# A change to a kernel

A Trainium2 kernel in raw Bass. Each change is traced through the code before it is run; then its result is given, and at the end why.

## The inputs

From the reference program:

~~~python
kernel_name = 'mk_xattn_seq_d4_seqx_r8_dd26f0'
~~~

The reference program's inputs, by name, type and shape:

~~~text
x: float32 [16, 64, 128]
ctx_1024: float32 [16, 64, 128]
itok_BxS_0_255: int32 [16, 64]
mask_BxS2_bf1: bool [16, 64]
L0_xattn_sa_in_w: float32 [384, 128]
L0_xattn_sa_in_b: float32 [384]
L0_xattn_sa_out_w: float32 [128, 128]
L0_xattn_sa_out_b: float32 [128]
L0_xattn_ca_q_w: float32 [128, 128]
L0_xattn_ca_q_b: float32 [128]
L0_xattn_ca_k_w: float32 [128, 128]
L0_xattn_ca_k_b: float32 [128]
L0_xattn_ca_v_w: float32 [128, 128]
L0_xattn_ca_v_b: float32 [128]
L0_xattn_ca_o_w: float32 [128, 128]
L0_xattn_ca_o_b: float32 [128]
L0_xattn_ffn_w1: float32 [512, 128]
L0_xattn_ffn_b1: float32 [512]
L0_xattn_ffn_w2: float32 [128, 512]
L0_xattn_ffn_b2: float32 [128]
L0_xattn_ln1_g: float32 [128]
L0_xattn_ln1_b: float32 [128]
L0_xattn_ln2_g: float32 [128]
L0_xattn_ln2_b: float32 [128]
L0_xattn_ln3_g: float32 [128]
L0_xattn_ln3_b: float32 [128]
L1_xattn_W_state: float32 [128, 128]
L1_xattn_b_state: float32 [128]
L1_xattn_W_token: float32 [128, 128]
L1_xattn_b_token: float32 [128]
L1_xattn_W_out: float32 [128, 128]
L1_xattn_b_out: float32 [128]
L1_xattn_W_upd: float32 [256, 128]
L1_xattn_b_upd: float32 [128]
L1_xattn_ln_gamma: float32 [128]
L1_xattn_ln_beta: float32 [128]
L2_xattn_Wq: float32 [128, 128]
L2_xattn_bq: float32 [128]
L2_xattn_Wk: float32 [128, 128]
L2_xattn_bk: float32 [128]
L2_xattn_Wv: float32 [128, 128]
L2_xattn_bv: float32 [128]
L2_xattn_W1: float32 [512, 128]
L2_xattn_b1: float32 [512]
L2_xattn_W2: float32 [128, 512]
L2_xattn_b2: float32 [128]
L2_xattn_ln_g: float32 [128]
L2_xattn_ln_b: float32 [128]
L3_xattn_gamma_q: float32 [128]
L3_xattn_gamma_kv: float32 [128]
L3_xattn_Wq: float32 [128, 128]
L3_xattn_Wk: float32 [128, 128]
L3_xattn_Wv: float32 [128, 128]
L3_xattn_Wo: float32 [128, 128]
~~~

## The kernel

This version passes the check below. Parts that the changes do not touch are left out, as marked.

~~~python
import concourse.bass as bass
from concourse import mybir
from contextlib import ExitStack
B, T, D, H, DH = 16, 64, 128, 16, 8
TOK = B * T
G = 4
GB = B // G
GT = GB * T
NJ = GT // 128
SP_ = H // 2
TERMS = 6
Q_PART = (0, 0, 0, 1, 1, 2)
K_PART = (0, 1, 2, 0, 1, 0)
R_TERMS = TERMS * 16
R_MASK = R_TERMS + 2
R_ALL = R_MASK + 4
STRIDE = 4
K16 = T // STRIDE
F_CHUNKS = 4
EPS = 1e-5
EPS_RMS = 1.1920929e-07
EPS_DEN = 1e-6
SCALE = DH ** -0.5
BIG = 1e30
KEY_BIG = 3e38
CST = 397
MATS = ["ident", "center", "sa_q", "sa_k", "sa_v",
        "ca_q", "ca_k", "ca_v", "l1_q", "l1_k", "l1_v", "sa_o", "ca_o", "l1_updT", "l1_updsT", "l1_outT",
        "l2_q", "l2_k", "l2_v", "l3_q", "l3_k", "l3_v", "l3_o",
        "f_w1_0", "f_w1_1", "f_w1_2", "f_w1_3", "f_w2_0", "f_w2_1", "f_w2_2", "f_w2_3",
        "g_w1_0", "g_w1_1", "g_w1_2", "g_w1_3", "g_w2_0", "g_w2_1", "g_w2_2", "g_w2_3"]
FIRST_MATS = 5
NEXT_MATS = 23
COLS = ["sa_qb", "sa_kb", "ca_qb", "ca_kb", "l1_qb", "l1_kb", "l2_qb", "l2_kb",
# ... lines 35 to 37 left out
ATT = ["sa", "ca", "l1", "l2", "l3"]
S_UNITS = {"sa": NJ * 2, "ca": 1, "l1": NJ * 2, "l2": NJ * 2, "l3": 0}
T_UNITS = {"sa": GB, "ca": 1, "l1": GB, "l2": GB, "l3": GB}
P_SLOTS = 4
STACK = {"sa": 0, "l1": 1, "l2": 0, "l3": 1}
V_BASE = {"sa": 0, "ca": 1, "l1": 0, "l2": 2, "l3": 0}
VALUES = {"sa": 0, "ca": 1, "l1": 0, "l2": 1, "l3": 0}
V_BEFORE = {"l1": "sa", "l3": "l1"}
WC_OF = {"sa": 0, "ca": 1, "l1_upd": 2, "l1_res": 3, "f": 4, "l1": 8}
ROW_OF = {"sa": 0, "ca": 1, "f": 2, "l1": 3, "l2": 4}
X_OF = {"x0": 0, "x1": 1, "x2": 0, "x3": 1, "x4": 0, "x5": 1, "x6": 0}
X_FROM = {"x1": "sa", "x2": "ca", "x3": "f", "x4": "l1", "x5": "l2"}
X_IN = {"sa": "x0", "ca": "x1", "f": "x2", "l1": "x3", "l2": "x4", "g": "x5", "l3": "x6"}
X_OUT = {"sa": "x1", "ca": "x2", "f": "x3", "l1": "x4", "l2": "x5"}
OWN = {"q": ["q_parts"], "m": ["m_row"], "av": ["divide"], "flip": ["attT"], "z": ["scale"], "flip_x": ["ln"],
       "h": ["gelu"], "y": ["x6"], "ms": ["floor"], "out": ["fin"]}
TURNS = {"s": ["max"], "k": ["k_parts"], "v": ["v_even", "v_odd"], "ctx_rows": ["ctx_normed"],
         "weights": ["weights_kept"]}
def timetable():
    jobs, tail = {}, {}
    def add(engine, cost, step, name="", g=0, i=0, after=()):
        jobs[step, name, g, i] = (engine, cost, [k if len(k) == 4 else k + (0,) * (4 - len(k)) for k in after])
        return (step, name, g, i)
# ... lines 61 to 64 left out
    def load(name):
        return ("load", name, 0, 0)
# ... lines 67 to 136 left out
    for g in groups:
        k = load("x")
        def attention(name, k):
# ... lines 140 to 164 left out
            for i in range(T_UNITS[name]):
                t = add("pe", {"ca": 1.7, "l2": .7, "l3": .7}.get(name, .45), "t", name, g, i, after=stacked)
                p = add("act", .5, "exp", name, g, i, after=[t] + ([band, cms] if name == "sa" else []))
                if name == "l3":
                    p = add("dve", .6, "square", name, g, i, after=[p])
                avs.append(add("pe", .9, "av", name, g, i, after=[p, ("v_even", name, g)]
                               + ([("v_odd", name, g)] if name != "ca" else []) + (avs[-1:] or floored)))
            k = add("dve", .6, "divide", name, g, after=avs)
            k = add("pe", .45, "flip", name, g, after=[k])
            return add("act", .3, "attT", name, g, after=[k])
        def norm(name, k):
            k = add("pe", 2.6 if name == "f" else 1.3, "z", name, g, after=[k, ("weights_kept", "", 0, 1), ("weights_kept", "", 0, 3)])
            k = add("act", .4, "var", name, g, after=[k])
            k = add("pool", .4, "rstd", name, g, after=[k])
            k = add("dve", .35, "scale", name, g, after=[k])
            k = add("pe", .45, "flip_x", name, g, after=[k])
            return add("act", .5, "ln", name, g, after=[k] + ([("k", "ca", 0)] if name == "sa" else []))
        def hidden(name, k):
            for i in range(2):
                h = add("pe", .9, "h", name, g, i, after=[k])
                k = add("act", .8, "gelu", name, g, i, after=[h] + (
                    [("k_low", "l2", gg) for gg in groups] + [("ctx_normed", "", gg) for gg in groups]
                    + [("kc_rows", ""), ("k_rows", "", 0, 1)] if name == "f" else [("k_low", "l3", g)]))
            return k
# ... lines 189 to 201 left out
    for k, (_, _, after) in jobs.items():
        for x in after:
            users.setdefault(x, []).append(k)
    def way(k):
        if k not in tail:
            tail[k] = jobs[k][1] + HOP + max([way(u) for u in users.get(k, [])], default=0)
        return tail[k]
# ... lines 209 to 211 left out
    while waiting:
# ... lines 213 to 240 left out
        engine, cost, _ = jobs[k]
# ... lines 242 to 247 left out
        ready.remove(k)
        ready |= {u for u in users.get(k, []) if u in waiting and all(x in end for x in jobs[u][2])}
        if k[0] in TURNS:
            turns.append(k)
# ... lines 252 to 254 left out
HOP, DMA_HOP, LEAD, TABLE_LOAD = .2, 2., 10., 1.3
ORDER = timetable()
SEEN = {}
NTH = {}
for k_ in ORDER:
    SEEN[k_[0]] = NTH[k_] = SEEN.get(k_[0], 0) + 1
TURN = [k_ for k_ in ORDER if k_[0] in TURNS]
T_ORDER = [k_ for k_ in ORDER if k_[0] == "t"]
L3_ORDER = [k_ for k_ in T_ORDER if k_[1] == "l3"]
def nth(step, name="", g=0, i=0):
    return NTH[step, name, g, i]
def nth_all(step, name=""):
    return max(n for k, n in NTH.items() if k[:2] == (step, name))
def nth_of_layer(step, name, g, i=0):
    return sum(k[:2] == (step, name) and n <= NTH[step, name, g, i] for k, n in NTH.items())
def readers(key):
    return [(r, NTH[(r,) + key[1:]]) for r in {**OWN, **TURNS}[key[0]] if (r,) + key[1:] in NTH]
def own_before(step, name, g, i=0):
    mine = [k for k in ORDER if k[0] in OWN and k[2] == g and not (k[0] == "av" and k[3])]
    n = mine.index((step, name, g, i))
    if not n:
        return []
    k = mine[n - 1]
    return readers(k) if k[0] != "av" else [("divide", NTH["divide", k[1], g, 0])]
def turn(step, name, g, i=0):
    n = TURN.index((step, name, g, i))
    return n % 2, (readers(TURN[n - 2]) if n >= 2 else [])
def build(nc, a, out):
    F, BF = mybir.dt.float32, mybir.dt.bfloat16
    ALU, ACT, AX = mybir.AluOpType, mybir.ActivationFunctionType, mybir.AxisListType
    ctx = ExitStack()
    with ctx:
        def sb(name, shape, dt=F):
            return ctx.enter_context(nc.sbuf_tensor(f"{name}_sb", shape, dt))
        sems = {}
        def sem(name):
            if name not in sems:
                sems[name] = ctx.enter_context(nc.semaphore(name))
            return sems[name]
        W = sb("W", [128, len(MATS), 128])
        V = sb("V", [128, len(COLS)])
        def mat(n):
            return W[:, MATS.index(n), :]
        def col(n):
            return V[:, COLS.index(n):COLS.index(n) + 1]
# ... lines 300 to 302 left out
        k_full = hid[:, 0, :].rearrange("p (g n) -> p g n", g=G)
        k_rest = hid[:, 1, :].rearrange("p (g n) -> p g n", g=G)
# ... lines 305 to 307 left out
        q_rest = sb("q_rest", [128, G, GT])
        q_part = sb("q_part", [128, 3, G, GT], BF)
        kc_part = sb("kc_part", [128, 3, B * K16], BF)
        k_part = sb("k_part", [128, 3, TOK], BF)
        attT = q_full
        att = q_rest[:, :, :].rearrange("p g (j d) -> p g j d", j=NJ)
        fin = q_full
        q_stack = sb("q_stack", [128, G, SP_, GT], BF)
        k_stack = [sb(f"k_stack{i}", [128, SP_, 2, TOK], BF) for i in range(2)]
        kc_stack = sb("kc_stack", [128, SP_, 2, K16 * B], BF)
# ... lines 318 to 320 left out
        probs = sb("probs", [128, P_SLOTS, SP_ * T])
# ... lines 322 to 326 left out
        m_col = sb("m_col", [128, G, NJ, SP_, 2])
        m_part = sb("m_part", [128, G, NJ, 2, 2, SP_], BF)
        m_row = sb("m_row", [32, G, GT], BF)
        rden = sb("rden", [128, G, NJ, H])
        var = sb("var", [128, G, NJ])
        vare = sb("vare", [128, G, NJ])
        rstd = sb("rstd", [128, G, NJ])
        half = sb("half", [128, 8])
        WC = sb("WC", [128, 9, 128])
        rows = sb("rows", [1, 5, 128])
        ones_row = sb("ones_row", [1, 128])
        ones_col = sb("ones_col", [128, 1])
# ... lines 339 to 347 left out
        cms = sb("cms", [128, B // 2])
        cmse = sb("cmse", [128, B // 2])
        crs = sb("crs", [128, B // 2])
        floor = sb("floor", [128, G, NJ])
        bank = [ctx.enter_context(nc.psum_tensor(f"bank{g}", [128, 512], F)) for g in range(G)]
        s_bank = [ctx.enter_context(nc.psum_tensor(f"s_bank{i}", [128, 512], F)) for i in range(2)]
        t_bank = [ctx.enter_context(nc.psum_tensor(f"t_bank{i}", [128, 512], F)) for i in range(2)]
        def X(x):
            return x_buf[X_OF[x]]
        def tok(g):
            return slice(g * GT, (g + 1) * GT)
        def keys(stack, rows_, s, b):
            return stack[0:rows_, s, :, :].rearrange("p e n -> p (e n)").rearrange("p (x b) -> p x b", b=B)[:, :, b]
        def stacked_k(eng, name):
            n = TERMS * 2 + (2 if name == "l1" else 0)
            eng.wait_ge(sem(f"{name}_k_stacked"), 16 * n)
        def paired(name, side, t, g, x):
            if side == "q":
                return q_part[:, t, g, :], x
            if name == "ca":
                return kc_part[:, t, :], x
            return (k_part[:, t, :].rearrange("p (k b) -> p b k", b=B)[:, g * GB:(g + 1) * GB],
                    x.rearrange("p (b k) -> p b k", b=GB))
# ... lines 371 to 401 left out
            def k_rows(i):
                sp.wait_ge(sem("const_ready"), 5)
                if i:
                    sp.wait_ge(sem("k_zero"), nth_all("k_zero"))
                else:
                    sp.wait_ge(sem("k_zero_first"), 2)
                    sp.dma_start(q_stack[R_TERMS:R_MASK, :, :, :].rearrange("r g s n -> r (g s) n"),
                                 q_ones[:].unsqueeze(1).to_broadcast([2, G * SP_, GT])
                                 ).then_inc(sem("q_ones_stacked"), 16)
                sp.dma_start(k_stack[i][R_MASK:R_ALL, :, :, :].rearrange("r s e n -> r s (e n)"),
                             k_ones.rearrange("r e n -> r (e n)").unsqueeze(1).to_broadcast([4, SP_, 2 * TOK])
                             ).then_inc(sem(f"k_rows{i}"), 16)
            def kc_rows():
                sp.wait_ge(sem("kc_zero"), nth("kc_zero"))
                sp.wait_ge(sem("const_ready"), 5)
                for e in range(2):
                    sp.dma_start(kc_stack[R_MASK:R_ALL, :, e, :],
                                 k_ones[:, e, 0:B * K16].unsqueeze(1).to_broadcast([4, SP_, B * K16])
                                 ).then_inc(sem("kc_rows"), 16)
            def km_stack():
                sp.wait_ge(sem("key_mask"), nth("key_mask"))
                sp.wait_ge(sem("k_zero"), nth_all("k_zero"))
                for e in range(2):
                    sp.dma_start(k_stack[1][R_TERMS + e:R_TERMS + e + 1, :, e, :],
                                 km[:].unsqueeze(1).to_broadcast([1, SP_, TOK])).then_inc(sem("l1_k_stacked"), 16)
            def q_to_stack(name, g):
                sp.wait_ge(sem("q_low"), nth("q_low", name, g))
                if name != "sa":
                    before = ATT[ATT.index(name) - 1]
                    sp.wait_ge(sem("t"), nth("t", before, g, T_UNITS[before] - 1))
                for t in range(TERMS):
                    sp.dma_start(q_stack[16 * t:16 * t + 16, g, :, :], q_part[:, Q_PART[t], g, :]
                                 ).then_inc(sem(f"q_stacked{g}"), 16)
# ... lines 435 to 454 left out
        def _(pe):
            def take(step, name, g, i=0):
                for reader, n in own_before(step, name, g, i):
                    pe.wait_ge(sem(reader), n)
                return bank[g]
            def take_turn(step, name, g, i=0):
                which, before = turn(step, name, g, i)
                for reader, n in before:
                    pe.wait_ge(sem(reader), n)
                return s_bank[which]
            def mm(o, l, r, start=True, stop=True):
                return pe.matmul(o, l, r, start=start, stop=stop)
            def x_ready(name, g):
                x = X_IN[name]
                if x == "x0":
                    pe.wait_ge(sem("x_loaded"), 16)
                elif x == "x6":
                    pe.wait_ge(sem("x6"), nth("x6", "g", g))
                else:
                    pe.wait_ge(sem("ln"), nth("ln", X_FROM[x], g))
# ... lines 475 to 535 left out
            def values_ca(g):
                o = take_turn("v", "ca", g)
                pe.wait_ge(sem("w2_loaded"), 16)
                pe.wait_ge(sem("ctx_rep"), 1)
                for i in range(GB):
                    b = g * GB + i
                    for pi in range(2):
                        rows_ = ctx_rep[:, b, pi, :, :, :].rearrange("p a e k -> p (a e k)")
                        w = mat("ca_v").rearrange("p (a c n) -> p a c n", a=4, c=2)[:, :, pi, :]
                        c = (i * 2 + pi) * 64
                        last = mm(o[:, c:c + 64].rearrange("p (a n) -> p a n", a=4), rows_, w)
                last.then_inc(sem("v"), 1)
# ... lines 548 to 579 left out
            def max_rows(name, g):
                o = take("m", name, g)[0:32, 0:GT // 2].bitcast(BF)
                pe.wait_ge(sem("max_parts"), nth("max_parts", name, g))
                pe.wait_ge(sem("const_ready"), 5)
                for j in range(NJ):
                    last = pe.transpose(o[:, j * 128:(j + 1) * 128],
                                        m_part[:, g, j, :, :, :].rearrange("p a e s -> p (a e s)"), identb[:, :])
                last.then_inc(sem("m"), 1)
            def scores_t(name, g, i):
                u = T_ORDER.index(("t", name, g, i))
                if i == 0:
                    if name == "l3":
                        pe.wait_ge(sem(f"q_stacked{g}"), 16 * TERMS * (ATT.index(name) + 1))
                        stacked_k(pe, name)
                        pe.wait_ge(sem("band"), 1)
                    else:
                        pe.wait_ge(sem(f"m_stacked{g}"), 16 * (ATT.index(name) + 1))
                        pe.wait_ge(sem("q_ones_stacked"), 16)
                        if name == "ca":
                            pe.wait_ge(sem("kc_rows"), 32)
                        else:
                            pe.wait_ge(sem(f"k_rows{STACK[name]}"), 16)
                if u >= 2:
                    pe.wait_ge(sem("exp"), nth(*("exp",) + T_ORDER[u - 2][1:]))
                o = t_bank[u % 2]
                if name == "ca":
                    for ii in range(GB):
                        b = g * GB + ii
                        for s in range(SP_):
                            c, k = 32 * (s // 2), ii * 128 + (s % 2) * 64
                            last = mm(o[c:c + 32, k:k + 64], keys(kc_stack, R_ALL, s, b),
                                      q_stack[0:R_ALL, g, s, ii * T:(ii + 1) * T])
                    last.then_inc(sem("t"), 1)
                    return
                b = g * GB + i
                r = R_TERMS if name == "l3" else R_ALL
                masked = name in ("l2", "l3")
                if masked:
                    m = causal[:, 1, :] if name == "l2" else band[:, b * T:(b + 1) * T]
                    mm(o[:, :].rearrange("p (s q) -> p s q", s=SP_), two_i[:, :],
                       m.unsqueeze(1).to_broadcast([64, SP_, 64]))
                for s in range(SP_):
                    last = pe.matmul(o[:, s * T:(s + 1) * T], keys(k_stack[STACK[name]], r, s, b),
                                     q_stack[0:r, g, s, i * T:(i + 1) * T],
                                     start=not masked, stop=True, skip_group_check=masked)
                last.then_inc(sem("t"), 1)
            def attend(name, g, i):
                u = T_ORDER.index(("t", name, g, i))
                if i == 0:
                    take("av", name, g)
                    pe.wait_ge(sem("v_even"), nth("v_even", name, g))
                    if name != "ca":
                        pe.wait_ge(sem("v_odd"), nth("v_odd", name, g))
                    pe.wait_ge(sem("v_base"), nth("v_base", i=V_BASE[name]))
                if name == "l3":
                    pe.wait_ge(sem("square"), nth("square", name, g, i))
                else:
                    pe.wait_ge(sem("exp"), nth("exp", name, g, i))
                ve = v_ext[VALUES[name]]
                for ii in range(GB) if name == "ca" else (i,):
                    b = g * GB + ii
                    c = 64 * (ii % 2)
                    o = bank[g][c:c + 64, (ii // 2) * 144:(ii // 2) * 144 + 144]
                    if name == "ca":
                        for pi in range(2):
                            last = mm(o.rearrange("p (a c n) -> p a c n", a=4, c=2)[:, :, pi, :],
                                      probs[:, u % P_SLOTS, ii * 128 + pi * 64:ii * 128 + pi * 64 + 64],
                                      ve[:, b, :, :, :].rearrange("p s e n -> p (s e n)")[:, pi * 72:pi * 72 + 72]
                                      .rearrange("p (a n) -> p a n", a=4))
                    else:
                        for s in range(SP_):
                            last = mm(o[:, s * 18:s * 18 + 18], probs[:, u % P_SLOTS, s * T:(s + 1) * T],
                                      ve[:, b, s, :, :].rearrange("p e n -> p (e n)"))
                last.then_inc(sem("av"), 1)
            def flip(step, name, g, signal):
                o = take(step, name, g)
                pe.wait_ge(sem(signal), nth(signal, name, g))
                for j in range(NJ):
                    last = pe.transpose(o[:, j * 128:(j + 1) * 128], att[:, g, j, :], mat("ident"))
                last.then_inc(sem(step), 1)
            def centred(name, g):
# ... lines 661 to 667 left out
                for j in range(NJ):
# ... lines 669 to 673 left out
                        for c in range(F_CHUNKS):
                            last = mm(o, hid[:, c, t], WC[:, WC_OF["f"] + c, :], start=False, stop=c == F_CHUNKS - 1)
                    else:
                        w = mat("center") if name == "l2" else WC[:, WC_OF[name], :]
                        last = mm(o, attT[:, g, j * 128:(j + 1) * 128], w, start=False)
                last.then_inc(sem("z"), 1)
            def hidden(name, g, i):
                x_ready(name, g)
                o = take("h", name, g, i)
                for c in range(2):
                    last = mm(o[:, c * GT:(c + 1) * GT], mat(f"{name}_w1_{2 * i + c}"), X(X_IN[name])[:, tok(g)])
                last.then_inc(sem("h"), 1)
            for step, name, g, i in ORDER:
# ... lines 687 to 700 left out
                elif step == "q":
# ... lines 702 to 705 left out
                    o = take("q", name, g)
                    mm(o[:, 0:GT], mat(f"{name}_q"), X(X_IN[name])[:, tok(g)]).then_inc(sem("q"), 1)
                elif step == "s":
                    scores(name, g, i)
# ... lines 710 to 712 left out
                    scores_t(name, g, i)
                elif step == "av":
                    attend(name, g, i)
                elif step == "flip":
                    flip("flip", name, g, "divide")
                elif step == "z":
                    centred(name, g)
# ... lines 720 to 730 left out
                elif step == "ms":
                    o = take("ms", name, g)
                    pe.wait_ge(sem("x_sq"), nth("x_sq", name, g))
                    for j in range(NJ):
                        last = mm(o[:, j:j + 1], k_full[:, g, j * 128:(j + 1) * 128], ones_col[:, :])
                    last.then_inc(sem("ms"), 1)
                elif step == "out":
                    o = take("out", "", g)
# ... lines 739 to 745 left out
        def _(act):
# ... lines 747 to 773 left out
            def value_half(name, g):
                act.wait_ge(sem("v"), nth("v", name, g))
                act.wait_ge(sem("v_base"), nth("v_base", i=V_BASE[name]))
                if name in V_BEFORE:
                    act.wait_ge(sem("av"), nth_all("av", V_BEFORE[name]))
                src = s_bank[turn("v", name, g)[0]][64:128, 0:256].rearrange("p (c d) -> p c d", d=DH)
                dst = v_ext[VALUES[name]][64:128, g * GB:(g + 1) * GB, :, :, :].rearrange("p b s e n -> p (b s) e n")
                act.activation(dst[:, :, 1, 0:DH], src, ACT.Copy).then_inc(sem("v_odd"), 1)
# ... lines 782 to 791 left out
                    act.wait_ge(sem("av"), nth(*("av",) + T_ORDER[u - P_SLOTS][1:]))
# ... lines 793 to 798 left out
            for step, name, g, i in ORDER:
# ... lines 800 to 833 left out
                    act.wait_ge(sem("flip"), nth("flip", name, g))
# ... lines 835 to 841 left out
                elif step == "ln":
# ... lines 843 to 845 left out
                    act.activation(X(X_OUT[name])[:, tok(g)], bank[g][:, 0:GT], ACT.Identity,
                                   bias=col(f"{name}_lb"), scale=col(f"{name}_lg")).then_inc(sem("ln"), 1)
                elif step == "gelu":
                    act.wait_ge(sem("h"), nth("h", name, g, i))
                    if name == "f" and i == 0:
                        act.wait_ge(sem("k_low"), nth_all("k_low", "l2"))
                        act.wait_ge(sem("ctx_rows"), nth_all("ctx_rows"))
                        act.wait_ge(sem("kc_rows"), 32)
# ... lines 854 to 860 left out
                    last.then_inc(sem("gelu"), 1)
                elif step == "x_sq":
                    act.wait_ge(sem("x6"), nth("x6", "g", g))
                    act.activation(k_full[:, g, :], X("x6")[:, tok(g)], ACT.Square, scale=D ** -0.5
                                   ).then_inc(sem("x_sq"), 1)
                elif step == "fin":
                    act.wait_ge(sem("out"), nth("out", "", g))
                    act.activation(fin[:, g, :], bank[g][:, 0:GT], ACT.Copy).then_inc(sem("fin"), 1)
        @block.vector
        def _(dve):
            def weights_kept(i):
                dve.wait_ge(sem("weights"), nth("weights", i=i))
                o = s_bank[turn("weights", "", 0, i)[0]]
                if i < 2:
                    last = dve.tensor_copy(WC[:, 4 * i:4 * i + 4, :].rearrange("p a n -> p (a n)"), o[:, :])
                elif i == 2:
                    dve.tensor_copy(WC[:, 8, :], o[:, 0:128])
                    last = dve.tensor_copy(rows[:, 4, :], o[0:1, 128:256])
                else:
                    last = dve.tensor_copy(rows[:, 0:4, :].rearrange("p a n -> p (a n)"), o[0:1, :])
                last.then_inc(sem("weights_kept"), 1)
# ... lines 882 to 890 left out
                                      ).then_inc(sem("v_even"), 1)
                    return
                if name in V_BEFORE:
                    dve.wait_ge(sem("av"), nth_all("av", V_BEFORE[name]))
                src = o[0:64, 0:256].rearrange("p (c d) -> p c d", d=DH)
                dst = v_ext[VALUES[name]][0:64, g * GB:(g + 1) * GB, :, :, :].rearrange("p b s e n -> p (b s) e n")
                dve.tensor_copy(dst[:, :, 0, 0:DH], src).then_inc(sem("v_even"), 1)
            def key_mask():
                dve.wait_ge(sem("km_loaded"), 16)
                dve.tensor_scalar(km[:].rearrange("p (k b) -> p b k", b=B),
                                  km_u8[:].rearrange("p (b k) -> p b k", b=B), -1.0, KEY_BIG, ALU.add, ALU.mult
                                  ).then_inc(sem("key_mask"), 1)
            def band_mask():
                dve.wait_ge(sem("idx_loaded"), 16)
                dve.tensor_scalar(dist, idx, cst[0:64, 386:387], None, ALU.subtract).then_inc(sem("distance"), 1)
                dve.wait_ge(sem("distance"), 1)
                dve.tensor_tensor(dist, dist, dist, ALU.mult).then_inc(sem("distance"), 1)
                dve.wait_ge(sem("distance"), 2)
                dve.tensor_scalar(band[:], dist, 1.0, -BIG, ALU.is_gt, ALU.mult).then_inc(sem("band"), 1)
            def maxima(name, g, i):
                dve.wait_ge(sem("s"), nth("s", name, g, i))
                if name == "ca":
                    o, w = m_col[:, g, :, :, :].rearrange("p j s e -> p (j s e)"), K16
                else:
                    o, w = m_col[:, g, i // 2, 4 * (i % 2):4 * (i % 2) + 4, :].rearrange("p s e -> p (s e)"), T
                dve.tensor_reduce(o, s_bank[turn("s", name, g, i)[0]][:, :].rearrange("p (c k) -> p c k", k=w),
                                  AX.X, ALU.max).then_inc(sem("max"), 1)
            def max_parts(name, g):
                dve.wait_ge(sem("max"), max(nth("max", name, g, i) for i in range(S_UNITS[name])))
                src = m_col[:, g, :, :, :].rearrange("p j s e -> p j e s")
                dve.tensor_scalar(m_part[:, g, :, 0, :, :], src, -1.0, None, ALU.mult).then_inc(sem("max_hi"), 1)
                dve.wait_ge(sem("max_hi"), nth("max_parts", name, g))
                dve.tensor_tensor(m_part[:, g, :, 1, :, :], src, m_part[:, g, :, 0, :, :], ALU.add
                                  ).then_inc(sem("max_parts"), 1)
            def divide(name, g):
                src = bank[g][:, 0:NJ * 144].rearrange("p (h n) -> p h n", n=DH + 1)
                rd = rden[:, g, :, :].rearrange("p j h -> p (j h)")
                dve.wait_ge(sem("av"), nth("av", name, g, T_UNITS[name] - 1))
                den = src[:, :, DH]
                if name == "l3":
                    dve.wait_ge(sem("floor"), nth("floor", name, g))
                    dve.tensor_tensor(rden[:, g, :, :], den.rearrange("p (j h) -> p j h", j=NJ),
                                      floor[:, g, :].unsqueeze(2).to_broadcast([128, NJ, H]),
                                      ALU.max).then_inc(sem("den_floored"), 1)
                    dve.wait_ge(sem("den_floored"), nth_of_layer("divide", name, g))
                    den = rd
                dve.reciprocal(rd, den).then_inc(sem("rden"), 1)
                dve.wait_ge(sem("rden"), nth("divide", name, g))
                dve.tensor_tensor(att[:, g, :, :].rearrange("p j (h n) -> p (j h) n", n=DH), src[:, :, 0:DH],
                                  rd.unsqueeze(2).to_broadcast([128, NJ * H, DH]), ALU.mult
                                  ).then_inc(sem("divide"), 1)
            dve.memset(k_stack[0][:, 0:4, :, :].bitcast(F), 0.0).then_inc(sem("k_zero_first"), 1)
            dve.memset(ones_row[:], 1.0)
            dve.memset(ones_col[:], 1.0)
            dve.memset(q_ones[:], 1.0).then_inc(sem("const_ready"), 1)
            for step, name, g, i in ORDER:
# ... lines 947 to 971 left out
                                      ).then_inc(sem("k_rest"), 1)
                elif step == "k_mid":
                    dve.wait_ge(sem("k_rest"), nth("k_rest", name, g))
# ... lines 975 to 996 left out
                elif step == "q_rest":
                    dve.wait_ge(sem("q_parts"), nth("q_parts", name, g))
                    dve.tensor_tensor(q_rest[:, g, :], q_full[:, g, :], q_part[:, 0, g, :], ALU.subtract
                                      ).then_inc(sem("q_rest"), 1)
                elif step == "q_mid":
                    dve.wait_ge(sem("q_rest"), nth("q_rest", name, g))
                    dve.tensor_copy(q_part[:, 1, g, :], q_rest[:, g, :]).then_inc(sem("q_mid"), 1)
                elif step == "q_low":
                    dve.wait_ge(sem("q_mid"), nth("q_mid", name, g))
# ... lines 1006 to 1008 left out
                    maxima(name, g, i)
                elif step == "max_parts":
                    max_parts(name, g)
                elif step == "divide":
                    divide(name, g)
                elif step == "scale":
                    dve.wait_ge(sem("rstd"), nth("rstd", name, g))
                    dve.tensor_tensor(att[:, g, :, :], bank[g][:, 0:GT].rearrange("p (j d) -> p j d", j=NJ),
                                      rstd[:, g, :].unsqueeze(2).to_broadcast([128, NJ, 128]), ALU.mult
                                      ).then_inc(sem("scale"), 1)
                elif step == "x6":
                    dve.wait_ge(sem("y"), nth("y", "g", g))
                    dve.scalar_tensor_tensor(X("x6")[:, tok(g)], bank[g][:, 0:GT], col("g_b2"), X("x5")[:, tok(g)],
                                             ALU.add, ALU.add).then_inc(sem("x6"), 1)
                elif step == "floor":
                    dve.wait_ge(sem("ms"), nth("ms", name, g))
                    dve.tensor_scalar(floor[:, g, :], bank[g][:, 0:NJ], EPS_DEN / SCALE ** 2,
                                      EPS_RMS * EPS_DEN / SCALE ** 2, ALU.mult, ALU.add).then_inc(sem("floor"), 1)
                elif step == "square":
                    u = T_ORDER.index(("t", name, g, i))
                    n = L3_ORDER.index(("t", name, g, i))
                    dve.wait_ge(sem("exp"), nth("exp", name, g, i))
                    dve.wait_ge(sem("av"), nth(*("av",) + T_ORDER[u - P_SLOTS][1:]))
                    dve.tensor_tensor(probs[:, u % P_SLOTS, :], relu[:, n % 2, :], relu[:, n % 2, :], ALU.mult
                                      ).then_inc(sem("square"), 1)
        @block.gpsimd
        def _(pool):
            def v_base(i):
# ... lines 1037 to 1039 left out
                if i == 1:
                    flat = v_ext[1][:, :, :, :, :].rearrange("p b s e n -> p (b s e) n")
                    pool.tensor_copy(flat[:, :, DH].rearrange("p (c a) -> p c a", a=8),
                                     e_mask.unsqueeze(1).to_broadcast([128, 2 * B, 8])).then_inc(sem("v_base"), 1)
                    return
                if i == 2:
                    pool.wait_ge(sem("av"), nth_all("av", "ca"))
# ... lines 1047 to 1093 left out
def kernel(**inp):
    import numpy as np
    import concourse.bacc as bacc
    from concourse.bass_utils import run_bass_kernel_spmd
    def arr(n):
        return np.asarray(inp[n])
    def by_feature(w):
        return w.reshape(w.shape[:-1] + (SP_, 2, DH)).swapaxes(-3, -2).swapaxes(-2, -1).reshape(w.shape)
    L0, L1, L2, L3 = "L0_xattn_", "L1_xattn_", "L2_xattn_", "L3_xattn_"
    sa_w, sa_b = arr(L0 + "sa_in_w"), arr(L0 + "sa_in_b")
    upd, tokw = arr(L1 + "W_upd"), arr(L1 + "W_token")
    f1, f2 = arr(L0 + "ffn_w1").T, arr(L0 + "ffn_w2")
    g1, g2 = arr(L2 + "W1").T, arr(L2 + "W2").T
    m = {
# ... lines 1108 to 1110 left out
        "ca_q": by_feature(arr(L0 + "ca_q_w").T), "ca_k": by_feature(arr(L0 + "ca_k_w").T),
        "ca_v": arr(L0 + "ca_v_w").T,
        "l1_q": by_feature(arr(L1 + "W_state")), "l1_k": by_feature(tokw), "l1_v": tokw,
        "sa_o": arr(L0 + "sa_out_w"), "ca_o": arr(L0 + "ca_o_w"),
        "l1_updT": upd[D:].T, "l1_updsT": upd[:D].T, "l1_outT": arr(L1 + "W_out").T,
        "l2_q": by_feature(arr(L2 + "Wq").T), "l2_k": by_feature(arr(L2 + "Wk").T), "l2_v": arr(L2 + "Wv").T,
        "l3_q": by_feature(arr(L3 + "Wq").T), "l3_k": by_feature(arr(L3 + "Wk").T), "l3_v": arr(L3 + "Wv").T,
        "l3_o": arr(L3 + "Wo").T,
    }
    for c in range(F_CHUNKS):
        s = slice(c * D, (c + 1) * D)
        m[f"f_w1_{c}"], m[f"f_w2_{c}"] = f1[:, s], f2[:, s]
        m[f"g_w1_{c}"], m[f"g_w2_{c}"] = g1[:, s], g2[s, :]
    v = {
        "sa_qb": by_feature(sa_b[0:D]), "sa_kb": by_feature(sa_b[D:2 * D]), "sa_vb": sa_b[2 * D:],
        "ca_qb": by_feature(arr(L0 + "ca_q_b")), "ca_kb": by_feature(arr(L0 + "ca_k_b")),
        "l1_qb": by_feature(arr(L1 + "b_state")), "l1_kb": by_feature(arr(L1 + "b_token")),
        "l2_qb": by_feature(arr(L2 + "bq")), "l2_kb": by_feature(arr(L2 + "bk")),
        "sa_ob": arr(L0 + "sa_out_b"), "ca_vb": arr(L0 + "ca_v_b"), "ca_ob": arr(L0 + "ca_o_b"),
        "f_b2": arr(L0 + "ffn_b2"), "l1_tb": arr(L1 + "b_token"), "l1_ob": arr(L1 + "b_out"),
        "l1_ub": arr(L1 + "b_upd"), "l2_vb": arr(L2 + "bv"), "g_b2": arr(L2 + "b2"),
        "sa_lg": arr(L0 + "ln1_g"), "sa_lb": arr(L0 + "ln1_b"), "ca_lg": arr(L0 + "ln2_g"), "ca_lb": arr(L0 + "ln2_b"),
        "f_lg": arr(L0 + "ln3_g"), "f_lb": arr(L0 + "ln3_b"), "l1_lg": arr(L1 + "ln_gamma"),
# ... lines 1134 to 1151 left out
    a = {n: nc.dram_tensor(f"in_{n}", x.shape, mybir.dt.from_np(x.dtype), kind="ExternalInput").ap()
         for n, x in arrays.items()}
    out = nc.dram_tensor("out", (TOK, D), mybir.dt.float32, kind="ExternalOutput").ap()
# ... lines 1155 to 1158 left out
~~~

## The check

Each version is built for the chip and then run in the instruction-level simulator with its race detector on. The run must end, and the outputs must be finite and agree with the reference within bounds. A version can fail by a data race, a semaphore race, a deadlock, NaN or inf, wrong values, a read of memory that it has not written, or a refusal by the build. The simulator fills memory that was never written with NaN and refuses most reads of bytes that still belong to an earlier tile.

## Change 1, to the kernel above

~~~diff
--- before.py
+++ after.py
@@ -26,7 +26,7 @@
 CST = 397
 MATS = ["ident", "center", "sa_q", "sa_k", "sa_v",
         "ca_q", "ca_k", "ca_v", "l1_q", "l1_k", "l1_v", "sa_o", "ca_o", "l1_updT", "l1_updsT", "l1_outT",
-        "l2_q", "l2_k", "l2_v", "l3_q", "l3_k", "l3_v", "l3_o",
+        "l2_q", "l2_k", "l2_v", "l3_q", "l3_k", "l3_v", "l3_o", "center_att",
         "f_w1_0", "f_w1_1", "f_w1_2", "f_w1_3", "f_w2_0", "f_w2_1", "f_w2_2", "f_w2_3",
         "g_w1_0", "g_w1_1", "g_w1_2", "g_w1_3", "g_w2_0", "g_w2_1", "g_w2_2", "g_w2_3"]
 FIRST_MATS = 5
@@ -38,6 +38,8 @@
 ATT = ["sa", "ca", "l1", "l2", "l3"]
 S_UNITS = {"sa": NJ * 2, "ca": 1, "l1": NJ * 2, "l2": NJ * 2, "l3": 0}
 T_UNITS = {"sa": GB, "ca": 1, "l1": GB, "l2": GB, "l3": GB}
+UNIT_BATCH = (0, 1, 3, 2)
+UNIT_SLOT = (0, 1, 2, 1)
 P_SLOTS = 4
 STACK = {"sa": 0, "l1": 1, "l2": 0, "l3": 1}
 V_BASE = {"sa": 0, "ca": 1, "l1": 0, "l2": 2, "l3": 0}
@@ -167,10 +169,12 @@
                 p = add("act", .5, "exp", name, g, i, after=[t] + ([band, cms] if name == "sa" else []))
                 if name == "l3":
                     p = add("dve", .6, "square", name, g, i, after=[p])
-                avs.append(add("pe", .9, "av", name, g, i, after=[p, ("v_even", name, g)]
-                               + ([("v_odd", name, g)] if name != "ca" else []) + (avs[-1:] or floored)))
-            k = add("dve", .6, "divide", name, g, after=avs)
-            k = add("pe", .45, "flip", name, g, after=[k])
+                avs.append(add("pe", .9 if name == "ca" else .5, "av", name, g, i, after=[p, ("v_even", name, g)]
+                               + ([("v_odd", name, g)] if name != "ca" else []) + (avs[-1:] or floored)
+                               + ([("divide", name, g, 0)] if i == 3 else [])))
+                if i != 2 and i != 0 or name == "ca":
+                    k = add("dve", .6, "divide", name, g, i // 2, after=avs[-2:])
+            k = add("pe", .45 if name == "ca" else .8, "flip", name, g, after=[k])
             return add("act", .3, "attT", name, g, after=[k])
         def norm(name, k):
             k = add("pe", 2.6 if name == "f" else 1.3, "z", name, g, after=[k, ("weights_kept", "", 0, 1), ("weights_kept", "", 0, 3)])
@@ -263,6 +267,8 @@
 L3_ORDER = [k_ for k_ in T_ORDER if k_[1] == "l3"]
 def nth(step, name="", g=0, i=0):
     return NTH[step, name, g, i]
+def nth_last(step, name, g):
+    return max(n for k, n in NTH.items() if k[:3] == (step, name, g))
 def nth_all(step, name=""):
     return max(n for k, n in NTH.items() if k[:2] == (step, name))
 def nth_of_layer(step, name, g, i=0):
@@ -275,7 +281,7 @@
     if not n:
         return []
     k = mine[n - 1]
-    return readers(k) if k[0] != "av" else [("divide", NTH["divide", k[1], g, 0])]
+    return readers(k) if k[0] != "av" else [("divide", nth_last("divide", k[1], g))]
 def turn(step, name, g, i=0):
     n = TURN.index((step, name, g, i))
     return n % 2, (readers(TURN[n - 2]) if n >= 2 else [])
@@ -311,6 +317,7 @@
         k_part = sb("k_part", [128, 3, TOK], BF)
         attT = q_full
         att = q_rest[:, :, :].rearrange("p g (j d) -> p g j d", j=NJ)
+        att_b = q_rest[:, :, :].rearrange("p g (b d) -> p g b d", b=GB)
         fin = q_full
         q_stack = sb("q_stack", [128, G, SP_, GT], BF)
         k_stack = [sb(f"k_stack{i}", [128, SP_, 2, TOK], BF) for i in range(2)]
@@ -327,7 +334,7 @@
         m_col = sb("m_col", [128, G, NJ, SP_, 2])
         m_part = sb("m_part", [128, G, NJ, 2, 2, SP_], BF)
         m_row = sb("m_row", [32, G, GT], BF)
-        rden = sb("rden", [128, G, NJ, H])
+        rden = sb("rden", [128, G, GB, SP_])
         var = sb("var", [128, G, NJ])
         vare = sb("vare", [128, G, NJ])
         rstd = sb("rstd", [128, G, NJ])
@@ -348,7 +355,7 @@
         cms = sb("cms", [128, B // 2])
         cmse = sb("cmse", [128, B // 2])
         crs = sb("crs", [128, B // 2])
-        floor = sb("floor", [128, G, NJ])
+        floor = sb("floor", [128, G, GB])
         bank = [ctx.enter_context(nc.psum_tensor(f"bank{g}", [128, 512], F)) for g in range(G)]
         s_bank = [ctx.enter_context(nc.psum_tensor(f"s_bank{i}", [128, 512], F)) for i in range(2)]
         t_bank = [ctx.enter_context(nc.psum_tensor(f"t_bank{i}", [128, 512], F)) for i in range(2)]
@@ -611,7 +618,7 @@
                                       q_stack[0:R_ALL, g, s, ii * T:(ii + 1) * T])
                     last.then_inc(sem("t"), 1)
                     return
-                b = g * GB + i
+                b = g * GB + UNIT_BATCH[i]
                 r = R_TERMS if name == "l3" else R_ALL
                 masked = name in ("l2", "l3")
                 if masked:
@@ -620,7 +627,7 @@
                        m.unsqueeze(1).to_broadcast([64, SP_, 64]))
                 for s in range(SP_):
                     last = pe.matmul(o[:, s * T:(s + 1) * T], keys(k_stack[STACK[name]], r, s, b),
-                                     q_stack[0:r, g, s, i * T:(i + 1) * T],
+                                     q_stack[0:r, g, s, UNIT_BATCH[i] * T:(UNIT_BATCH[i] + 1) * T],
                                      start=not masked, stop=True, skip_group_check=masked)
                 last.then_inc(sem("t"), 1)
             def attend(name, g, i):
@@ -636,21 +643,32 @@
                 else:
                     pe.wait_ge(sem("exp"), nth("exp", name, g, i))
                 ve = v_ext[VALUES[name]]
-                for ii in range(GB) if name == "ca" else (i,):
-                    b = g * GB + ii
-                    c = 64 * (ii % 2)
-                    o = bank[g][c:c + 64, (ii // 2) * 144:(ii // 2) * 144 + 144]
-                    if name == "ca":
+                if name == "ca":
+                    for ii in range(GB):
+                        c = 64 * (ii % 2)
+                        o = bank[g][c:c + 64, (ii // 2) * 144:(ii // 2) * 144 + 144]
                         for pi in range(2):
                             last = mm(o.rearrange("p (a c n) -> p a c n", a=4, c=2)[:, :, pi, :],
                                       probs[:, u % P_SLOTS, ii * 128 + pi * 64:ii * 128 + pi * 64 + 64],
-                                      ve[:, b, :, :, :].rearrange("p s e n -> p (s e n)")[:, pi * 72:pi * 72 + 72]
-                                      .rearrange("p (a n) -> p a n", a=4))
-                    else:
-                        for s in range(SP_):
-                            last = mm(o[:, s * 18:s * 18 + 18], probs[:, u % P_SLOTS, s * T:(s + 1) * T],
-                                      ve[:, b, s, :, :].rearrange("p e n -> p (e n)"))
+                                      ve[:, g * GB + ii, :, :, :].rearrange("p s e n -> p (s e n)")
+                                      [:, pi * 72:pi * 72 + 72].rearrange("p (a n) -> p a n", a=4))
+                else:
+                    if i == 3:
+                        pe.wait_ge(sem("divide"), nth("divide", name, g, 0))
+                    b = g * GB + UNIT_BATCH[i]
+                    for a in range(4):
+                        o = UNIT_SLOT[i] * 144 + a * 36
+                        last = mm(bank[g][:, o:o + 36], probs[:, u % P_SLOTS, a * 128:(a + 1) * 128],
+                                  ve[:, b, 2 * a:2 * a + 2, :, :].rearrange("p s e n -> p (s e n)"))
                 last.then_inc(sem("av"), 1)
+            def flip_att(name, g):
+                o = take("flip", name, g)
+                pe.wait_ge(sem("divide"), nth_last("divide", name, g))
+                for i in range(GB):
+                    for c in range(2):
+                        h = slice(64 * c, 64 * c + 64)
+                        last = mm(o[h, i * T:(i + 1) * T], att_b[h, g, i, :], mat("ident")[h, h])
+                last.then_inc(sem("flip"), 1)
             def flip(step, name, g, signal):
                 o = take(step, name, g)
                 pe.wait_ge(sem(signal), nth(signal, name, g))
@@ -674,7 +692,7 @@
                         for c in range(F_CHUNKS):
                             last = mm(o, hid[:, c, t], WC[:, WC_OF["f"] + c, :], start=False, stop=c == F_CHUNKS - 1)
                     else:
-                        w = mat("center") if name == "l2" else WC[:, WC_OF[name], :]
+                        w = mat("center_att") if name == "l2" else WC[:, WC_OF[name], :]
                         last = mm(o, attT[:, g, j * 128:(j + 1) * 128], w, start=False)
                 last.then_inc(sem("z"), 1)
             def hidden(name, g, i):
@@ -713,6 +731,8 @@
                     scores_t(name, g, i)
                 elif step == "av":
                     attend(name, g, i)
+                elif step == "flip" and name != "ca":
+                    flip_att(name, g)
                 elif step == "flip":
                     flip("flip", name, g, "divide")
                 elif step == "z":
@@ -731,8 +751,9 @@
                 elif step == "ms":
                     o = take("ms", name, g)
                     pe.wait_ge(sem("x_sq"), nth("x_sq", name, g))
-                    for j in range(NJ):
-                        last = mm(o[:, j:j + 1], k_full[:, g, j * 128:(j + 1) * 128], ones_col[:, :])
+                    for n in range(GB):
+                        sq = (k_full if n < 2 else k_rest)[:, g, n % 2 * 128:n % 2 * 128 + 128]
+                        last = mm(o[:, n:n + 1], sq, ones_col[:, :])
                     last.then_inc(sem("ms"), 1)
                 elif step == "out":
                     o = take("out", "", g)
@@ -861,8 +882,12 @@
                     last.then_inc(sem("gelu"), 1)
                 elif step == "x_sq":
                     act.wait_ge(sem("x6"), nth("x6", "g", g))
-                    act.activation(k_full[:, g, :], X("x6")[:, tok(g)], ACT.Square, scale=D ** -0.5
-                                   ).then_inc(sem("x_sq"), 1)
+                    for n, sq in enumerate((k_full, k_rest)):
+                        x = X("x6")[:, g * GT + n * 128:g * GT + n * 128 + 128].rearrange("p (b q) -> p b q", b=2)
+                        last = act.activation(sq[:, g, :].rearrange("p (b c q) -> p b c q", b=2, c=2),
+                                              x.unsqueeze(2).to_broadcast([128, 2, 2, T]), ACT.Square,
+                                              scale=D ** -0.5)
+                    last.then_inc(sem("x_sq"), 1)
                 elif step == "fin":
                     act.wait_ge(sem("out"), nth("out", "", g))
                     act.activation(fin[:, g, :], bank[g][:, 0:GT], ACT.Copy).then_inc(sem("fin"), 1)
@@ -922,23 +947,40 @@
                 dve.wait_ge(sem("max_hi"), nth("max_parts", name, g))
                 dve.tensor_tensor(m_part[:, g, :, 1, :, :], src, m_part[:, g, :, 0, :, :], ALU.add
                                   ).then_inc(sem("max_parts"), 1)
-            def divide(name, g):
+            def divide_ca(g):
                 src = bank[g][:, 0:NJ * 144].rearrange("p (h n) -> p h n", n=DH + 1)
-                rd = rden[:, g, :, :].rearrange("p j h -> p (j h)")
-                dve.wait_ge(sem("av"), nth("av", name, g, T_UNITS[name] - 1))
-                den = src[:, :, DH]
-                if name == "l3":
-                    dve.wait_ge(sem("floor"), nth("floor", name, g))
-                    dve.tensor_tensor(rden[:, g, :, :], den.rearrange("p (j h) -> p j h", j=NJ),
-                                      floor[:, g, :].unsqueeze(2).to_broadcast([128, NJ, H]),
-                                      ALU.max).then_inc(sem("den_floored"), 1)
-                    dve.wait_ge(sem("den_floored"), nth_of_layer("divide", name, g))
-                    den = rd
-                dve.reciprocal(rd, den).then_inc(sem("rden"), 1)
-                dve.wait_ge(sem("rden"), nth("divide", name, g))
+                rd = rden[:, g, :, :].rearrange("p b h -> p (b h)")
+                dve.wait_ge(sem("av"), nth("av", "ca", g))
+                dve.reciprocal(rd, src[:, :, DH]).then_inc(sem("rden"), 1)
+                dve.wait_ge(sem("rden"), nth("divide", "ca", g))
                 dve.tensor_tensor(att[:, g, :, :].rearrange("p j (h n) -> p (j h) n", n=DH), src[:, :, 0:DH],
                                   rd.unsqueeze(2).to_broadcast([128, NJ * H, DH]), ALU.mult
                                   ).then_inc(sem("divide"), 1)
+            def divide(name, g, i):
+                src = bank[g][:, 144 * i:144 * i + 288].rearrange("p (x c m) -> p x c m", x=8, c=2)
+                rd = rden[:, g, 2 * i:2 * i + 2, :].rearrange("p b h -> p (b h)")
+                dve.wait_ge(sem("av"), max(nth("av", name, g, 2 * i), nth("av", name, g, 2 * i + 1)))
+                den = src[:, :, 0, DH::DH + 1]
+                if name == "l3":
+                    dve.wait_ge(sem("floor"), nth("floor", name, g))
+                    dve.tensor_tensor(rd.rearrange("p (b a e) -> p b a e", b=2, e=2),
+                                      den.rearrange("p (b a) e -> p b a e", b=2),
+                                      floor[:, g, 2 * i:2 * i + 2].unsqueeze(2).unsqueeze(3).to_broadcast([128, 2, 4, 2]),
+                                      ALU.max).then_inc(sem("den_floored"), 1)
+                    dve.wait_ge(sem("den_floored"), nth_of_layer("divide", name, g, i))
+                    dve.reciprocal(rd, rd).then_inc(sem("rden"), 1)
+                else:
+                    dve.reciprocal(rd.rearrange("p (x e) -> p x e", e=2), den).then_inc(sem("rden"), 1)
+                dve.wait_ge(sem("rden"), nth("divide", name, g, i))
+                for c in range(2):
+                    h = slice(64 * c, 64 * c + 64)
+                    for e in range(2):
+                        last = dve.tensor_tensor(
+                            att_b[h, g, 2 * i:2 * i + 2, :].rearrange("p b (a e n) -> p (b a) e n", a=4, e=2)[:, :, e, :],
+                            src[h, :, c, e * (DH + 1):e * (DH + 1) + DH],
+                            rd[h, :].rearrange("p (x e) -> p x e", e=2)[:, :, e].unsqueeze(2).to_broadcast([64, 8, DH]),
+                            ALU.mult)
+                last.then_inc(sem("divide"), 1)
             dve.memset(k_stack[0][:, 0:4, :, :].bitcast(F), 0.0).then_inc(sem("k_zero_first"), 1)
             dve.memset(ones_row[:], 1.0)
             dve.memset(ones_col[:], 1.0)
@@ -1009,8 +1051,10 @@
                     maxima(name, g, i)
                 elif step == "max_parts":
                     max_parts(name, g)
+                elif step == "divide" and name == "ca":
+                    divide_ca(g)
                 elif step == "divide":
-                    divide(name, g)
+                    divide(name, g, i)
                 elif step == "scale":
                     dve.wait_ge(sem("rstd"), nth("rstd", name, g))
                     dve.tensor_tensor(att[:, g, :, :], bank[g][:, 0:GT].rearrange("p (j d) -> p j d", j=NJ),
@@ -1022,7 +1066,7 @@
                                              ALU.add, ALU.add).then_inc(sem("x6"), 1)
                 elif step == "floor":
                     dve.wait_ge(sem("ms"), nth("ms", name, g))
-                    dve.tensor_scalar(floor[:, g, :], bank[g][:, 0:NJ], EPS_DEN / SCALE ** 2,
+                    dve.tensor_scalar(floor[:, g, :], bank[g][:, 0:GB], EPS_DEN / SCALE ** 2,
                                       EPS_RMS * EPS_DEN / SCALE ** 2, ALU.mult, ALU.add).then_inc(sem("floor"), 1)
                 elif step == "square":
                     u = T_ORDER.index(("t", name, g, i))
@@ -1099,6 +1143,8 @@
         return np.asarray(inp[n])
     def by_feature(w):
         return w.reshape(w.shape[:-1] + (SP_, 2, DH)).swapaxes(-3, -2).swapaxes(-2, -1).reshape(w.shape)
+    def att_order(w):
+        return w.reshape(w.shape[:-1] + (4, 2, 2 * DH)).swapaxes(-3, -2).reshape(w.shape)
     L0, L1, L2, L3 = "L0_xattn_", "L1_xattn_", "L2_xattn_", "L3_xattn_"
     sa_w, sa_b = arr(L0 + "sa_in_w"), arr(L0 + "sa_in_b")
     upd, tokw = arr(L1 + "W_upd"), arr(L1 + "W_token")
@@ -1111,23 +1157,24 @@
         "ca_q": by_feature(arr(L0 + "ca_q_w").T), "ca_k": by_feature(arr(L0 + "ca_k_w").T),
         "ca_v": arr(L0 + "ca_v_w").T,
         "l1_q": by_feature(arr(L1 + "W_state")), "l1_k": by_feature(tokw), "l1_v": tokw,
-        "sa_o": arr(L0 + "sa_out_w"), "ca_o": arr(L0 + "ca_o_w"),
-        "l1_updT": upd[D:].T, "l1_updsT": upd[:D].T, "l1_outT": arr(L1 + "W_out").T,
+        "sa_o": att_order(arr(L0 + "sa_out_w")), "ca_o": arr(L0 + "ca_o_w"),
+        "l1_updT": upd[D:].T, "l1_updsT": upd[:D].T, "l1_outT": att_order(arr(L1 + "W_out").T),
         "l2_q": by_feature(arr(L2 + "Wq").T), "l2_k": by_feature(arr(L2 + "Wk").T), "l2_v": arr(L2 + "Wv").T,
         "l3_q": by_feature(arr(L3 + "Wq").T), "l3_k": by_feature(arr(L3 + "Wk").T), "l3_v": arr(L3 + "Wv").T,
-        "l3_o": arr(L3 + "Wo").T,
+        "l3_o": att_order(arr(L3 + "Wo")).T,
+        "center_att": att_order(np.eye(D, dtype=np.float32) - np.float32(1 / D)).T,
     }
     for c in range(F_CHUNKS):
         s = slice(c * D, (c + 1) * D)
         m[f"f_w1_{c}"], m[f"f_w2_{c}"] = f1[:, s], f2[:, s]
         m[f"g_w1_{c}"], m[f"g_w2_{c}"] = g1[:, s], g2[s, :]
     v = {
-        "sa_qb": by_feature(sa_b[0:D]), "sa_kb": by_feature(sa_b[D:2 * D]), "sa_vb": sa_b[2 * D:],
+        "sa_qb": by_feature(sa_b[0:D]), "sa_kb": by_feature(sa_b[D:2 * D]), "sa_vb": att_order(sa_b[2 * D:]),
         "ca_qb": by_feature(arr(L0 + "ca_q_b")), "ca_kb": by_feature(arr(L0 + "ca_k_b")),
         "l1_qb": by_feature(arr(L1 + "b_state")), "l1_kb": by_feature(arr(L1 + "b_token")),
         "l2_qb": by_feature(arr(L2 + "bq")), "l2_kb": by_feature(arr(L2 + "bk")),
         "sa_ob": arr(L0 + "sa_out_b"), "ca_vb": arr(L0 + "ca_v_b"), "ca_ob": arr(L0 + "ca_o_b"),
-        "f_b2": arr(L0 + "ffn_b2"), "l1_tb": arr(L1 + "b_token"), "l1_ob": arr(L1 + "b_out"),
+        "f_b2": arr(L0 + "ffn_b2"), "l1_tb": att_order(arr(L1 + "b_token")), "l1_ob": arr(L1 + "b_out"),
         "l1_ub": arr(L1 + "b_upd"), "l2_vb": arr(L2 + "bv"), "g_b2": arr(L2 + "b2"),
         "sa_lg": arr(L0 + "ln1_g"), "sa_lb": arr(L0 + "ln1_b"), "ca_lg": arr(L0 + "ln2_g"), "ca_lb": arr(L0 + "ln2_b"),
         "f_lg": arr(L0 + "ln3_g"), "f_lb": arr(L0 + "ln3_b"), "l1_lg": arr(L1 + "ln_gamma"),
~~~

### Trace

1. Hunks in order.
- `MATS` gains `center_att` at index 23, so `W` grows by 512 bytes per partition.
- `UNIT_BATCH = (0, 1, 3, 2)` and `UNIT_SLOT = (0, 1, 2, 1)` are new.
- The timetable now has two divides per group outside ca, and av unit 3 comes after divide 0.
- `nth_last` is new, and `own_before` uses it.
- `att_b` is a new view of `q_rest`; `rden` and `floor` are reshaped.
- `scores_t` takes its batch from `UNIT_BATCH`.
- `attend` issues four 128-row matmuls per unit into 144-column slots of `bank[g]`.
- `flip_att` is new, and z of l2 uses `center_att`.
- `ms` writes four columns; `x_sq` writes `k_full` and `k_rest`.
- `divide` is split into `divide_ca` and `divide(name, g, i)`; the floor step reads GB columns.
- Host weights get `att_order`.

2. Shapes in `attend`. `probs[:, slot, a * 128:(a + 1) * 128]` is two heads-pairs s = 2a, 2a+1 times 64 queries, so M = 128 with output partition c*64+q. The moving operand is `ve[:, b, 2 * a:2 * a + 2]`, which is 2*2*9 = 36 columns. Unit 0 writes columns 0..143, unit 1 writes 144..287, unit 2 writes 288..431, and unit 3 writes 144..287 again. The end, 432, is below 512, so one bank holds it. Every matmul starts and stops alone, so a cleared written-bit loses no partial sum.

3. Does the divide read the right batches? For i=0 the columns are 0..287, units 0 and 1, batches 0 and 1. For i=1 they are 144..431: slot 1 holds unit 3 (batch 2) and slot 2 holds unit 2 (batch 3). `att_b[h, g, 2 * i:2 * i + 2, :]` matches. The view 288 = 8*2*18 is exact.

4. Is `den = src[:, :, 0, DH::DH + 1]` wrong on partitions 64..127, whose own block is c=1? Column 8 of each value block is the key-half mask column, which makes the sum of probabilities. `e_mask` is broadcast the same over all s for ca. The base fill for the other layers is left out, but a denominator by key half must not depend on s. Block 0 then gives the same sum, at columns 8 and 17. The numerator takes block c with partitions `h`, which is the diagonal needed.

5. Can unit 3 overwrite slot 1 before divide 0 has read it? `if i == 3: pe.wait_ge(sem("divide"), nth("divide", name, g, 0))` holds it, and the increment sits on the last of divide 0's four products. DVE finishes in FIFO order, so slot 1 is safe.

6. What holds unit 2 while divide 0 reads? On DVE: `dve.wait_ge(sem("av"), max(nth("av", name, g, 2 * i), nth("av", name, g, 2 * i + 1)))`, which for i=0 is met after unit 1. On PE, unit 2 waits only for `exp` (or `square` in l3); the `take` and value waits stand under `if i == 0`, and the divide wait under `if i == 3`. So with sa, group 0, once unit 1 has signalled, divide 0 reads columns 0..287 of `bank[0]` on partitions 0..127 while unit 2's four matmuls write columns 288..431 of the same bank, all four quadrants. The columns are disjoint, but the bank and quadrants are the same.

7. Does another chain order the two? Unit 2's exp waits for its t and, outside l3 and only from the fifth unit in `T_ORDER` on, for the av four units earlier; neither is a divide. The rest of `exps` is left out, yet the diff does not change it, and a divide of unit pair 0 did not exist before it. In the timetable av 2 comes after `avs[-1:]`, not after divide 0. The timetable fixes each queue's order, not an order between PE and DVE. In l3 a `square` for unit 2, standing behind divide 0 on DVE, could supply one; sa, l1 and l2 have no `square`.

8. Weight of that. The Trainium skill, on PSUM, says that two engines in one bank and quadrant at once collide even on disjoint columns, with an error and damaged reads, and that guarding goes by bank and quadrant rather than by address. The former code had `nth("av", name, g, T_UNITS[name] - 1)`: the divide waited for the last unit, which kept PE out of the bank. That wait is gone. This is an unordered PE-write/DVE-read pair in each of 12 layer-group combinations, l3 aside.

9. Remaining places: semaphore counts. `rden` rises once per divide, ca included, matching `nth("divide", name, g, i)`. `den_floored` rises once per l3 divide, matching `nth_of_layer(..., i)`. Flip waits for `nth_last`, as does the next bank owner through `own_before`. ORDER is topological, since divide 0 is added at i=1 before av 3, so no cycle appears.

10. `flip_att`: K = 64, M = 64, with operands and output both at partitions `h`; c=0 and c=1 write different quadrants. Output row c*64+(a e n), column i*64+q. `att_order` regroups (a, c, 16) into (c, a, 16), matching the input axes of `sa_o`, `l1_outT`, `l3_o` and `center_att`, and the biases `sa_vb` and `l1_tb`. The ca weights keep the former order, as does its path.

11. `x_sq`: `k_full` gets batches 0 and 1 doubled, `k_rest` 2 and 3, and `ms` puts batch n in column n with partition (c q), as floor needs. Is `k_rest` still in use? It is `hid[:, 1, :]`; x6 waits for y, and y reads this group's hidden chunks, which the g gelu wrote after k_low of l3 in the timetable. The y lines and other views of `hid` are left out.

12. `center_att` at index 23 falls into the load after `NEXT_MATS`, beside `f_w1_0`. PE needs that matrix for h of f, earlier than z of l2. Its waits are in left-out lines, but any such wait precedes in PE order. The SBUF total cannot be formed from the printed allocations; growth is 544 bytes. The DVE operands pair one PSUM tensor with one SBUF tensor, which is legal.

13. Weighing: arithmetic, permutation, counters and slot reuse hold. The one fault is step 6: PE's unit 2 and DVE's divide 0 in the same `bank[g]`, ordered by nothing, first met in sa. The forecast is a race of the PSUM bank kind; the doubt is whether the detector judges by bank or only by bytes, where the columns are disjoint.

Verdict before the run: it fails with a data race (chance of passing: 31 in 100).

### Result

The version failed with a data race.

~~~text
PsumBankConflict: PSUM bank conflict (core 0): DVE READ(bank0) and the earlier PE WRITE(bank0) both use PSUM bank 0, partitions 0-31, and nothing orders them: the earlier instruction is PE instruction #231 and engine DVE is only synchronized with PE instructions through #219.
Prior Instruction I-731 :  PE Matmult out=[dt.float32@bank0_set+396:[[512, 128], [1, 36]]] in=[dt.float32@v_ext0_sb_set+540:[[2304, 128], [1, 36]], dt.float32@probs_sb_set+1408:[[2048, 128], [1, 128]]] start_tensor_calc=True stop_tensor_calc=True tile_size=(128, 128) tile_position=(0, 0)  update:S[av]++1
Current Instruction I-4282 : DVE Reciprocal wait:S[av]>=2 out=[dt.float32@rden_sb_set:[[128, 128], [1, 16]]] in=[dt.float32@bank0_set+8:[[512, 128], [36, 8], [9, 2]]]  update:S[rden]++1
  Fil
~~~

## Trying a fix

Step 6 found it: I-731's column 396 is unit 2's last matmul (288+3*36); the Reciprocal, I-4282, needs only `S[av]>=2`. PE must wait for divide 0 before unit 2, in `attend` and in the timetable; delaying the divide instead would lose slot 1's reuse. The message breaks off at `Fil`.

~~~diff
--- before.py
+++ after.py
@@ -172,5 +172,5 @@
                 avs.append(add("pe", .9 if name == "ca" else .5, "av", name, g, i, after=[p, ("v_even", name, g)]
                                + ([("v_odd", name, g)] if name != "ca" else []) + (avs[-1:] or floored)
-                               + ([("divide", name, g, 0)] if i == 3 else [])))
+                               + ([("divide", name, g, 0)] if i == 2 else [])))
                 if i != 2 and i != 0 or name == "ca":
                     k = add("dve", .6, "divide", name, g, i // 2, after=avs[-2:])
@@ -654,5 +654,5 @@
                                       [:, pi * 72:pi * 72 + 72].rearrange("p (a n) -> p a n", a=4))
                 else:
-                    if i == 3:
+                    if i == 2:
                         pe.wait_ge(sem("divide"), nth("divide", name, g, 0))
                     b = g * GB + UNIT_BATCH[i]
~~~

Unit 2 now starts after divide 0's last product, and unit 3 follows in PE order, so slot 1 stays guarded. Divide 1 waits for both later units, and `flip_att` for divide 1. The timetable edge keeps the queues free of a cycle: divide 0 needs only units 0 and 1. No count or space changes. The risk is a fault hidden behind the first, in the permuted weights or in `k_rest`, or a left-out ordering that the new timetable disturbs. Chance of passing: 85 in 100.

The patched version passed the check.

The pass confirms that the wait at unit 2 removes the conflict and that the timetable stays free of a deadlock; the patched version was not run on a chip. The patch cures the fault and gives up the overlap of unit 2 with divide 0.

Two statements are false. "delaying the divide instead would lose slot 1's reuse": a divide 0 delayed only to unit 2 keeps it. "divide 0 needs only units 0 and 1": l3 also waits for `floor`.

## Why change 1 failed

The deciding rule is on the Trainium skill's PSUM page, and the detector applies it: order two engines by bank and quadrant, not by columns. That page measured errors and damaged reads for overlapping accesses even at disjoint columns, so a chip run that overlaps them would be harmed (not run).

Before the change, the divide's wait for unit `T_UNITS[name] - 1` meant that no unit of that layer and group was still writing.

The trace in hindsight. The forecast was right. Steps 6 and 8 decided it: the missing wait, and the rule of bank and quadrant.

Step 4 has a false sentence. It says that `e_mask` is broadcast the same over all s for ca, but the printed copy `e_mask.unsqueeze(1).to_broadcast([128, 2 * B, 8])` repeats eight columns, four s by two e, so the pattern recurs every four s. This does not touch the verdict, since `divide_ca` keeps ca's former path.

Recounts agree: slots end at 432, ca and l3 aside there are 3*4 = 12 layer-group combinations, and growth is 512 + 32 = 544 bytes. The result settles step 13's doubt: the detector judges by bank, not by bytes.

Step 7 rested partly on the left-out lines of the `exp` step, step 4 on the left-out base fill, step 11 on left-out y lines, and step 12 on left-out load waits. The message bears only on the first. It shows the unordered pair in sa, group 0, alone; that all twelve combinations of step 8 have it is not shown, since other waits, placed by the partly left-out timetable, could order some of them. The trace named no second fault, and the patched version's run showed none.

To carry over. When two engines use one PSUM bank, check that each access by one is ordered against each access by the other to the same 32-partition quadrant, even when their columns are disjoint. Splitting a read so that it starts before the last matmul into the bank can take away an order that a single wait gave.
